# A change to a kernel

A Trainium2 kernel in raw Bass. Each change is traced through the code before it is run; then its result is given, and at the end why.

## The inputs

From the reference program:

~~~python
kernel_name = 'mk_xattn_ffn_d2_seqx_r8_fd53e4'
~~~

The reference program's inputs, by name, type and shape:

~~~text
x: float32 [4, 256, 256]
ctx_1024: float32 [4, 256, 128]
fside_BxSx2_0: float32 [4, 256, 2]
L0_xattn_in_proj_w: float32 [256, 128]
L0_xattn_conv_w: float32 [256, 1, 4]
L0_xattn_conv_b: float32 [256]
L0_xattn_x_proj_w: float32 [40, 256]
L0_xattn_dt_proj_w: float32 [256, 8]
L0_xattn_dt_proj_b: float32 [256]
L0_xattn_A_log: float32 [256, 16]
L0_xattn_D: float32 [256]
L0_ffn_w_gate: float32 [8, 256]
L0_ffn_w1: float32 [8, 704, 256]
L0_ffn_w2: float32 [8, 256, 704]
L0_ffn_w3: float32 [8, 704, 256]
L1_xattn_Wq: float32 [256, 256]
L1_xattn_Wkv: float32 [128, 512]
L1_xattn_Wout: float32 [256, 256]
L1_xattn_bout: float32 [256]
L1_ffn_ln_w: float32 [256]
L1_ffn_ln_b: float32 [256]
L1_ffn_W1: float32 [1024, 256]
L1_ffn_b1: float32 [1024]
L1_ffn_W2: float32 [256, 1024]
L1_ffn_b2: float32 [256]
~~~

## The kernel

This version passes the check below. Parts that the changes do not touch are left out, as marked.

~~~python
from contextlib import ExitStack
from functools import partial
import numpy as np
import concourse.bass as bass
from concourse import mybir
P = 128
B, L, H = 4, 256, 256
T = B * L
NT = T // P
CTX = 128
DI, NST, DTR, TAPS = 256, 16, 8, 4
ND = DI // P
PADL = L + TAPS - 1
E, I = 8, 704
IC = I // 2
KI = (I + P - 1) // P
SLOT_TILES = (2 * T + E * (P - 1)) // P
NHEAD, HD = 32, 8
HPU = 4
UNITS = B * NHEAD // HPU
HS = 32
F = 4 * H
BLK = 32
LUTN = 129
WSCALE = 256.0
SPLIT = 704
# ... lines 27 to 32 stand in the diff
I32, U32 = mybir.dt.int32, mybir.dt.uint32
ALU = mybir.AluOpType
ACT = mybir.ActivationFunctionType
AX = mybir.AxisListType
LOG1P = ((1.0093576, 1.1060659), (-0.08225361, 3.257479), (-1.4247395, 2.7021122), (-2.3216915, 0.43240824))
# ... lines 38 to 46 left out
CON, CON_N = _columns(("ident", P), ("lut", LUTN), ("lut_key", LUTN), ("expert_order", NT * E),
                      ("tile_index", SLOT_TILES + 1), ("ones", E), ("freq", NT * 8), ("rope_sign", NT * 8))
# ... lines 49 to 52 left out
def need(eng, sem, value):
    if not isinstance(value, int) or value > 0:
        eng.wait_ge(sem, value)
# ... lines 56 to 74 left out
def rounds_of(eng, count, late, step, turn, peel):
    loops = (count - peel) // turn
    for r in range(peel):
        step(r, r % turn)
    if loops:
        with eng.Fori(0, loops) as v:
            for j in range(turn):
                step(v * turn + (peel + j), (peel + j) % turn)
    for r in range(peel + loops * turn, count + late):
        step(r, r % turn)
def place_of(i):
# ... lines 86 to 91 stand in the diff
            if 0 <= r - late < count:
# ... lines 93 to 100 stand in the diff
        def sem(name):
            return ctx.enter_context(nc.semaphore(name))
        ps = ctx.enter_context(nc.psum_tensor("ps", [P, 8, 512], F32))
        xa = sb("resid", [P, NT, H])
        zrow = sb("zeros", [P, H])
        xn = sb("normed", [P, NT, H])
        ctxt = sb("ctx_t", [P, T])
        mixp = sb("mix_params", [P, MIX_N])
        dtp = sb("dt_proj", [P, DI])
        routep = sb("route_params", [P, ROUTE_N])
        cons = sb("constants", [P, CON_N])
        cons16 = sb("constants16", [P, 3 * P], F16)
        identb = sb("ident_b", [P, P], BF16)
        w1q = sb("w1_quant_t", [P, 2, F], BF16)
        w2q = sb("w2_quant_t", [P, F // P, H], BF16)
        stats = sb("stats", [P, NT, 6])
        mv = sb("mean_var", [P, NT, 2])
# ... lines 118 to 124 stand in the diff
        ang2 = sb("angles_reduced", [P, 2 * NT * 8])
        sin8 = sb("signed_sin", [P, NT * 8])
        rope_s = sb("rope_scratch", [P, H])
# ... lines 128 to 134 stand in the diff
        chunks_h = weights[:, 0:E * W13E].bitcast(F16).rearrange("p (i n two) -> p i n two", n=SPLIT, two=2)
        NSPLIT = E * W13E // SPLIT
        w2s = weights[:, E * W13E:].rearrange("p (e j n) -> p e j n", e=E, j=KI)
        class Carve:
            def __init__(self, base, at=0):
                self.base, self.at = base, at
            def __call__(self, n, dt=F32):
                words = n if dt in (F32, I32, U32) else (n + 1) // 2
# ... lines 143 to 146 left out
        def col(table, tensor, name, a=0, b=None):
            lo, hi = table[name]
            return tensor[:, lo + a:(hi if b is None else lo + b)]
        ident = col(CON, cons, "ident")
# ... lines 151 to 154 left out
        bcst = c(T, BF16)
        u = c(ND * T).rearrange("p (d t) -> p d t", d=ND)
        dts = c(ND * T).rearrange("p (d t) -> p d t", d=ND)
        dtu = c(ND * T).rearrange("p (d t) -> p d t", d=ND)
        decay = [c(T) for _ in range(4)]
        state = [c(T) for _ in range(4)]
        mixed_y = [c(T) for _ in range(ND)]
        acoef = c(ND * NST)
        c = Carve(work)
        crow = [c(T) for _ in range(2)]
        dtl = c(T)
        c2 = Carve(weights, EARLY * W13E + 16 * P)
        c2.at = EARLY * W13E + 16 * P + T // 2 + 3 * ND * T
        xpad = c2(ND * B * PADL).rearrange("p (d b l) -> p d b l", d=ND, b=B)
        conv = c2(ND * T).rearrange("p (d t) -> p d t", d=ND)
        c3 = Carve(weights, EARLY * W13E + 16 * P + T // 2 + 3 * ND * T)
        sp_abs, sp_exp, sp_relu, *sp_squares = (c3(ND * T).rearrange("p (d t) -> p d t", d=ND) for _ in range(5))
        sp_squares += [sp_abs, Carve(work, 4 * T)(ND * T).rearrange("p (d t) -> p d t", d=ND)]
        c3b = Carve(work, 3 * T)
        rem = c3b(T)
        in_x, in_mix, in_misc, in_con, in_late, in_ffnw, out_done = map(
# ... lines 176 to 188 stand in the diff
            sem, ("xproj_mm", "bc_top", "dtl_copied", "dt_mm", "sp_parts", "bc_split", "dt_ready", "a_ready"))
        b_mm, c_mm, c_copied, decay_done, drive_done, scan_done, prod_done, y_mm = map(
            sem, ("b_mm", "c_mm", "c_copied", "decay_done", "drive_done", "scan_done", "prod_done", "y_mm"))
        gate_done, gated, yt_mm, mixed = map(sem, ("gate_done", "gated", "yt_mm", "mixed"))
        xnt_mm, xnt_copied, logit_mm, picked, rank_mm = map(
            sem, ("xnt_mm", "xnt_copied", "logit_mm", "picked", "rank_mm"))
        wt_mm, wt_copied, wquant = map(sem, ("wt_mm", "wt_copied", "wquant"))
        row_in = [sem(f"row_in{i}") for i in range(HELD)]
        row_out = [sem(f"row_out{i}") for i in range(2)]
        row_mm, rowt_copied, up_mm, silu_done, h_done, ht_mm, ht_copied, down_mm, down_copied = map(
# ... lines 199 to 222 stand in the diff
        c = Carve(work)
        rt = [c(NT * E) for _ in range(12)]
        rt_lut = c(NT * LUTN)
        mask16 = c(NT * E, F16)
        small = [c(NT) for _ in range(6)]
        cum = c(4 * E)
        texp = c((SLOT_TILES + 1) * E)
        xnt_at = c.at
        xnt = c(2 * T).rearrange("p (k t) -> p k t", k=2)
        c = Carve(work, xnt_at)
        table = cons[:, CON["lut"][0]:CON["lut"][0] + H]
        xg = [c(2 * H, F16)] + [a.bitcast(F16) for a in (rope_s[:], zrow[:], table)]
        xgt = [c(4 * P, F16) for _ in range(2)]
        silu_h = [c(I) for _ in range(2)]
        hbuf = [c(KI * P) for _ in range(2)]
# ... lines 238 to 250 stand in the diff
        c = Carve(work)
        ht = [c(KI * P).rearrange("p (j s) -> p j s", j=KI) for _ in range(2)]
        yrow = [c(H) for _ in range(2)]
        assert c.at <= xnt_at
        rounded = [Carve(work, 4 * T + 64 + b * SPLIT // 2)(SPLIT, F16) for b in range(5)]
        rounded_late = Carve(mixp)(SPLIT, F16)
# ... lines 257 to 260 left out
        assert PER * SPLIT == W13E
        PIECES = [("scale", 0), ("round", 0)]
        for i in range(1, NSCAN):
            PIECES += [("scale", i), ("round", i), ("place", i - 1)]
        PIECES.append(("place", NSCAN - 1))
# ... lines 266 to 272 stand in the diff
        kst = c(UNITS * 2 * P, F16).rearrange("p (u t r) -> p u t r", u=UNITS, t=2)
        vst = c(UNITS * 2 * P).rearrange("p (u t r) -> p u t r", u=UNITS, t=2)
        rope_b = c(NT * H)
        orec = [c(4 * 2 * HPU) for _ in range(2)]
        rope_at = c.at
        rope_a = c(NT * H)
        xnt3 = c(2 * T).rearrange("p (k t) -> p k t", k=2)
# ... lines 280 to 284 left out
        c = Carve(work)
        TURN = 6
        qkt = [c(6 * P, F16) for _ in range(TURN)]
# ... lines 288 to 296 left out
        hqt = c(2 * T, BF16).rearrange("p (k t) -> p k t", k=2)
# ... lines 298 to 308 left out
        bank16 = [ps[:, b, :].bitcast(F16) for b in range(8)]
# ... lines 310 to 315 left out
        QUANT_FROM = 12
        VB, KB = (6, 7, 0, 3), (1, 2, 4, 5)
        QD = 2
        def of_units(st, t):
            return st.rearrange("p (b g) t (j r) -> p b g t j r", b=B, r=HS)[:, t // 2, :, t % 2]
        @block.sync
        def _(sp):
            sp.dma_start(ctxt[:], ctx_t).then_inc(in_mix, 16)
            sp.dma_start(mixp[:], mix).then_inc(in_mix, 16)
            sp.dma_start(dtp[96:96 + DTR, :], dt_proj).then_inc(in_mix, 16)
            sp.dma_start(xa[:], x.rearrange("(t p) h -> p t h", p=P)).then_inc(in_x, 16)
            sp.dma_start(sel, bc_select).then_inc(in_misc, 16)
            sp.dma_start(cons[:], con).then_inc(in_con, 16)
            sp.dma_start(cons16[:], con16).then_inc(in_con, 16)
            sp.dma_start(identb[:], ident_b).then_inc(in_con, 16)
            sp.dma_start(routep[:], route).then_inc(in_con, 16)
            if upto >= 2:
                def load_w13(e, loaded=in_w13):
                    sp.dma_start(w13s[:, e].rearrange("p m k n -> p (m k n)"), w13[e]).then_inc(loaded, 16)
                def load_w2(e):
                    sp.dma_start(w2s[:, e].rearrange("p j n -> p (j n)"), w2[e]).then_inc(in_w2, 16)
                for e in range(EARLY):
                    load_w13(e)
# ... lines 339 to 345 stand in the diff
                    load_w13(e, in_w13_late)
                store_normed(0)
                load_w2(0)
                store_normed(1)
                for e in range(1, E - 4):
                    load_w2(e)
                sp.wait_ge(row_in[0], 16)
# ... lines 353 to 371 stand in the diff
                sp.wait_ge(out_done, 16)
            else:
                for t in range(NT):
                    if t < LAST:
                        sp.wait_ge(f2_done, t + 1)
                    else:
                        sp.wait_ge(f2_last, t - LAST + 1)
                    sp.dma_start(out[t * P:(t + 1) * P, :], xa[:, t, :]).then_inc(out_done, 16)
                sp.wait_ge(out_done, 16 * NT)
        @block.gpsimd
        def _(pool):
# ... lines 383 to 390 left out
            def low_w(k):
                for i in range(NSCAN):
                    if ROUND_AT[i] == k:
                        pool.wait_ge(w_hi, i + 1)
                        nc.gpsimd.tensor_tensor(chunks_h[:, i, :, 1], chunks[:, i, :], rounded[i % 5], ALU.subtract) \
# ... lines 396 to 400 left out
            def split_piece(i):
# ... lines 402 to 404 left out
                nc.gpsimd.tensor_tensor(chunks_h[:, i, :, 1], chunks[:, i, :], rounded_late, ALU.subtract)                   .then_inc(w_lo, 1)
# ... lines 406 to 408 left out
            def gather_rows(i):
                if i >= HELD:
                    pool.wait_ge(row_mm, held_until(i))
                if place_of(i) == 3:
                    pool.wait_ge(gates_done, 1)
                pool.indirect_dma_start(
# ... lines 415 to 421 stand in the diff
            for i in range(NSCAN, NSPLIT):
                split_piece(i)
                if i - NSCAN < HELD - 3:
                    gather_rows(4 + i - NSCAN)
            for i in range(HELD + 1, HELD + TURNED):
                gather_rows(i)
            steps = [0]
            def rope_link(ins):
# ... lines 430 to 435 stand in the diff
            for t in range(NT):
                k = xn[:, t, :].rearrange("p (h r) -> p h r", r=HD)
                a = mixp[:, 0:H].rearrange("p (h r) -> p h r", r=HD)
# ... lines 439 to 464 stand in the diff
            pool.wait_ge(stack_zero, 2)
            def stack_q(t):
                pool.wait_ge(q_raw, (t - QD) // 2 + 1)
                q = rope_a[:, t * H:(t + 1) * H].rearrange("p (h r) -> p h r", r=HD)
                a = rope_s[:].rearrange("p (h r) -> p h r", r=HD)
                b = rope_b[:, t * H:(t + 1) * H].rearrange("p (h r) -> p h r", r=HD)
                cs = ang[:, 64 + t * 8:72 + t * 8].unsqueeze(1).broadcast_to([P, NHEAD, HD])
                sn = sin8[:, t * 8:t * 8 + 8].unsqueeze(1).broadcast_to([P, NHEAD, HD])
# ... lines 473 to 478 left out
                dst = of_units(qst, t)
                q = rope_a[:, t * H:(t + 1) * H].rearrange("p (g j r) -> p g j r", g=8, r=HD)
                nc.gpsimd.tensor_copy(dst[:, :, :, 0:8], q).then_inc(pq_step, 1)
                nc.gpsimd.tensor_copy(dst[:, :, :, 16:24], q).then_inc(pq_step, 1)
                pool.wait_ge(pq_step, 6 * (t - QD) + 6)
                nc.gpsimd.tensor_tensor(dst[:, :, :, 8:16], q, dst[:, :, :, 0:8], ALU.subtract) \
# ... lines 485 to 489 left out
            def copy_v(n, b):
                need(pool, pv_mm, n - 1)
                nc.gpsimd.tensor_copy(vu[b % 2], vst[:, bass.ds(n, 1)].rearrange("p a t r -> p (a t) r")) \
                  .then_inc(v_unit, 1)
                if isinstance(n, int) and n in (1, 3, 5):
# ... lines 495 to 499 left out
            nc.gpsimd.tensor_tensor(xa[:], xa[:], col(LATE, late_s, "bout").unsqueeze(1).broadcast_to([P, NT, H]),
                                    ALU.add).then_inc(bout_added, 1)
# ... lines 502 to 504 left out
            pool.wait_ge(bout_added, 1)
            bias_chain = [0]
            def bias_link(ins):
                bias_chain[0] += 1
                ins.then_inc(bias_step, 1)
                pool.wait_ge(bias_step, bias_chain[0])
# ... lines 511 to 515 left out
            nc.gpsimd.memset(thirty_second, 1.0 / 32).then_inc(bias_split, 1)
            def finish(t, b):
                pool.wait_ge(f2_rounded, t + 1)
                nc.gpsimd.tensor_tensor(r4[b], f2[b], xb[:, t, :], ALU.add).then_inc(f2_chain, 1)
                pool.wait_ge(f2_chain, t + 1)
                nc.gpsimd.tensor_tensor(xa[:, t, :], xa[:, t, :], r4[b], ALU.add).then_inc(f2_done, 1)
            unrolled(LAST, [(0, lambda t: finish(t, t % 2))])
        @block.tensor
        def _(pe):
# ... lines 525 to 560 left out
            def add_y(k):
# ... lines 562 to 570 left out
                for h in range(2):
                    if k == STEPS - 1:
                        pe.wait_ge(last_prod, h + 1)
# ... lines 574 to 605 left out
            def project_ctx(g, bank, first, done):
# ... lines 607 to 609 left out
                last.then_inc(done, 1)
# ... lines 611 to 648 left out
            pe.wait_ge(k_saved, NT // 2)
            pe.wait_ge(tokens_known, 1)
# ... lines 651 to 654 left out
            def turn_rows(i, b):
                pe.wait_ge(row_in[place_of(i)], 16 if i < HELD else 16 * ((i - HELD) // TURNED + 2))
# ... lines 657 to 660 left out
                last.then_inc(row_mm, 1)
# ... lines 662 to 713 left out
            pe.wait_ge(wquant, QN)
            pe.wait_ge(down_copied, SLOT_TILES)
# ... lines 716 to 733 left out
            pe.wait_ge(stacked, NT + QD)
            pe.wait_ge(q_raw, (NT - QD) // 2)
            pe.wait_ge(stack_ones, 1)
# ... lines 737 to 870 left out
            def turn_half(half):
                pe.wait_ge(hq_ready, half + 1)
# ... lines 873 to 889 left out
            pe.wait_ge(bias_split, 1)
# ... lines 891 to 921 left out
        def _(act):
            A = nc.scalar.activation
            ln_tiles = [0]
            def deviation(first=0, last=NT):
                ln_tiles[0] += last - first
                act.wait_ge(ln_mv, ln_tiles[0])
                A(sd[:, first:last], mv[:, first:last, 1], ACT.Sqrt, bias=eps_t).then_inc(ln_sd, 1)
# ... lines 929 to 935 left out
            for d in range(ND):
                act.wait_ge(conv_done, d + 1)
                A(u[:, d, :], conv[:, d, :], ACT.Silu, bias=col(MIX, mixp, "conv_b", d, d + 1)).then_inc(u_done, 1)
            act.wait_ge(ln_out, NT)
            A(xn[:], xn[:], ACT.Silu).then_inc(gate_done, 1)
# ... lines 941 to 944 left out
            A(acoef, col(MIX, mixp, "a_log"), ACT.Exp).then_inc(act_step, 1)
            act.wait_ge(act_step, 1)
# ... lines 947 to 972 left out
            def split_w(k):
                for (what, i), at in zip(PIECES, PIECE_AT):
# ... lines 975 to 980 left out
                    elif what == "round":
                        act.wait_ge(w_scaled, i + 1)
                        need(act, w_placed, i - 4)
# ... lines 984 to 992 left out
            A(sd[:, 0:1], ident[:, 0:1], ACT.Sqrt, bias=eps_t).then_inc(sqrt_ready, 1)
            def copy_normed(dst, bank, seen, steps=range(4)):
                for i in steps:
                    half, k = i // 2, i % 2
                    act.wait_ge(xnt_mm, seen + i + 1)
                    A(dst[:, k, half * 512:(half + 1) * 512], ps[:, bank + 2 * k + half, :], ACT.Copy) \
# ... lines 999 to 1006 left out
            act.wait_ge(sqrt_ready, 1)
            for half in range(2):
                deviation(half * NT // 2, (half + 1) * NT // 2)
            def round_rows(half):
                tiles = slice(half * NT // 2, (half + 1) * NT // 2)
                act.wait_ge(ln_out, NT + (half + 1) * NT // 2)
                A(xh[:, tiles, 0, :], xn[:, tiles, :], ACT.Copy).then_inc(hi_rows, 1)
            round_rows(0)
# ... lines 1015 to 1021 stand in the diff
            for g in range(NT // 2):
                act.wait_ge(k_mm, g + 1)
                A(xn[:, 2 * g:2 * g + 2, :], ps[:, KB[g], :], ACT.Copy).then_inc(k_saved, 1)
            def copy_rows(i, b):
                act.wait_ge(row_mm, i + 1)
                need(act, up_mm, 2 * i - 2)
                A(xgt[b], bank16[6][:, 0:4 * P], ACT.Copy).then_inc(rowt_copied, 1)
            def silus(i, b):
                act.wait_ge(up_mm, 2 * i + 1)
                need(act, h_done, i - 1)
                A(silu_h[b].rearrange("p (h n) -> p h n", h=2), ps[:, 0:2, 0:IC], ACT.Silu,
                  scale=1.0 / WSCALE).then_inc(silu_done, 1)
            def copy_ht(i, b):
                act.wait_ge(ht_mm, 2 * i + 1)
                need(act, down_mm, i - 1)
# ... lines 1037 to 1039 left out
            skewed(act, SLOT_TILES, [(2, copy_ht), (0, copy_rows), (1, silus)])
            if upto < 3:
                return
            def cast_tile(st, src, second, t):
                dst = of_units(st, t)
                src = src.rearrange("p (g j r) -> p g j r", g=8, r=HD)
                A(dst[:, :, :, 0:8], src, ACT.Copy).then_inc(cast_hi, 1)
                A(dst[:, :, :, second:second + 8], src, ACT.Copy).then_inc(cast_hi, 1)
            act.wait_ge(down_mm, SLOT_TILES)
            A(vst.rearrange("p u t r -> p (u t) r"), ident.unsqueeze(1).broadcast_to([P, 2 * UNITS, P]), ACT.Copy,
              scale=0.0).then_inc(vst_zero, 1)
            act.wait_ge(stack_ones, 1)
            act.wait_ge(k_roped, NT)
            for t in range(NT):
                cast_tile(kst, xn[:, t, :], 8, t)
            def stack_v(g):
                act.wait_ge(v_mm, g + 1)
                for t in range(2):
                    A(of_units(vst, 2 * g + t)[:, :, :, 0:HD],
                      ps[:, g, t * H:(t + 1) * H].rearrange("p (g j r) -> p g j r", g=8, r=HD),
# ... lines 1060 to 1091 left out
            def exps(n, b, heads):
                need(act, pv_mm, n - 1)
                for j in heads:
                    act.wait_ge(s_mm, HPU * n + (j + 1))
                    A(pexp[b % 2][:, 2 * j * L:2 * (j + 1) * L], ps[:, 4 + j % 2, :], ACT.Exp,
                      scale=float(1.0 / np.sqrt(HD))).then_inc(exp_done, 1)
# ... lines 1098 to 1128 left out
            def round_f(t, b):
                act.wait_ge(f1_mm, t + 1)
                need(act, gelu_done, t - 1)
                A(f1[b], ps[:, 2 * b:2 * b + 2, :], ACT.Copy).then_inc(f_rounded, 1)
            def gelus(t, b):
                act.wait_ge(f_rounded, t + 1)
# ... lines 1135 to 1143 left out
            def round_f2(t, b):
                act.wait_ge(f2_mm, t + 1)
                need(act, f2_done, t - 1)
                A(f2[b], ps[:, 6 + b, 0:H], ACT.Copy).then_inc(f2_rounded, 1)
# ... lines 1148 to 1151 left out
        def _(dve):
            v = nc.vector
            chain = [0]
            def link(ins):
                chain[0] += 1
                ins.then_inc(ln_chain, 1)
                dve.wait_ge(ln_chain, chain[0])
# ... lines 1159 to 1181 left out
            def ln_apply_affine(src, between, dst, weight, bias, tiles):
                ln_scale(tiles)
                for t in tiles:
                    outs[0] += 1
                    v.scalar_tensor_tensor(out=between[:, t, :], in0=src[:, t, :], scalar=mv[:, t, 0:1],
                                           in1=weight, op0=ALU.subtract, op1=ALU.mult).then_inc(ln_out, 1)
# ... lines 1188 to 1225 left out
            v.tensor_tensor(bcst[0:32, :], rem[0:32, :], bcst[0:32, :], ALU.subtract).then_inc(bc_split, 1)
# ... lines 1227 to 1247 left out
            def gate_first(k):
                if k == NST + 1:
                    dve.wait_ge(gate_done, 1)
                    dve.wait_ge(y_mm, NST)
                    v.tensor_tensor(mixed_y[0].rearrange("p (b l) -> p b l", b=B),
                                    ps[:, 6:8, :].rearrange("p a (b l) -> p (a b) l", b=2),
                                    xn[:].rearrange("p (b e) l -> p b e l", e=ND)[:, :, 0, :], ALU.mult) \
# ... lines 1255 to 1258 left out
            for h in range(2):
                st = state[(STEPS - 1) % 4][:, h * 512:(h + 1) * 512]
                v.tensor_tensor(st, st, ps[:, 4 + h, :], ALU.mult).then_inc(last_prod, 1)
            for h in range(2):
                dve.wait_ge(y_mm, STEPS + h)
                v.tensor_tensor(mixed_y[1][:, h * 512:(h + 1) * 512].rearrange("p (b l) -> p b l", b=2),
                                ps[:, 6 + h, :].rearrange("p (b l) -> p b l", b=2),
                                xn[:].rearrange("p (b e) l -> p b e l", e=ND)[:, 2 * h:2 * h + 2, 1, :], ALU.mult) \
                    .then_inc(gated, 1)
            def add_mixed(b):
                dve.wait_ge(yt_mm, b + 1)
                v.tensor_tensor(xa[:, 2 * b:2 * b + 2, :].rearrange("p a h -> p (a h)"),
                                xa[:, 2 * b:2 * b + 2, :].rearrange("p a h -> p (a h)"), ps[:, b, :], ALU.add) \
                    .then_inc(mixed, 1)
            for half in range(2):
                for b in range(2 * half, 2 * half + 2):
                    add_mixed(b)
                for b in range(2 * half, 2 * half + 2):
                    dve.wait_ge(mixed, b + 1)
                    for t in range(2 * b, 2 * b + 2):
                        ln_sums(xa, t)
# ... lines 1280 to 1282 left out
            for half in range(2):
                ln_apply(xa, xn, range(half * NT // 2, (half + 1) * NT // 2), back=1 - half)
            def rest_of_rows(half):
                tiles = slice(half * NT // 2, (half + 1) * NT // 2)
                dve.wait_ge(hi_rows, half + 1)
                v.tensor_tensor(xh[:, tiles, 1, :], xn[:, tiles, :], xh[:, tiles, 0, :], ALU.subtract) \
                    .then_inc(low_rows, 1)
            rest_of_rows(0)
# ... lines 1291 to 1300 stand in the diff
                link(v.tensor_reduce(am, amax_in, AX.X, ALU.max, apply_absolute_value=True))
                link(v.tensor_scalar(am, am, 2.0 ** -100, None, ALU.max))
                link(v.tensor_scalar(e2.bitcast(I32), am.bitcast(I32), 0x7F800000, None, ALU.bitwise_and))
                link(v.tensor_scalar(inv.bitcast(I32), e2.bitcast(I32), -1.0, float(0x7F000000 + (6 << 23)),
                                     ALU.mult, ALU.add))
                link(v.tensor_scalar(sc, e2, 1.0 / 64, None, ALU.mult))
            def mx_quant(dst, src, y, scr, nb):
# ... lines 1308 to 1312 left out
                link(v.tensor_scalar(y, y, MAGIC, -MAGIC, ALU.add, ALU.add))
                return v.scalar_tensor_tensor(out=blocks(dst), in0=blocks(y), scalar=127.0,
                                              in1=sc.unsqueeze(2).broadcast_to([P, nb, BLK]), op0=ALU.min,
                                              op1=ALU.mult)
            def quant_weights(m, step):
# ... lines 1318 to 1323 stand in the diff
                elif step == 1:
                    link(v.tensor_tensor(raw, raw, inv.unsqueeze(2).broadcast_to([P, 64, BLK]), ALU.mult))
                elif step == 2:
                    link(v.tensor_scalar(fw_raw, fw_raw, MAGIC, -MAGIC, ALU.add, ALU.add))
                else:
                    v.scalar_tensor_tensor(out=dst, in0=raw, scalar=127.0,
                                           in1=sc.unsqueeze(2).broadcast_to([P, 64, BLK]), op0=ALU.min,
                                           op1=ALU.mult).then_inc(wquant, 1)
# ... lines 1332 to 1341 left out
            link(v.tensor_tensor(v3(sh), v3(li), over(m_), ALU.subtract))
            link(v.tensor_scalar(sh, sh, -128.0, None, ALU.max))
            link(v.scalar_tensor_tensor(out=key, in0=sh, scalar=float(E), in1=col(CON, cons, "expert_order"),
# ... lines 1345 to 1357 left out
            link(v.tensor_tensor_scan(upto_, col(CON, cons, "ones"), tiles, 0.0, ALU.mult, ALU.add))
            link(v.tensor_tensor(before, upto_, tiles, ALU.subtract))
            link(v.scalar_tensor_tensor(out=v3(pe_), in0=before.unsqueeze(1).broadcast_to([P, NT, E]),
                                        scalar=float(P), in1=v3(ps[:, 3, 0:NT * E]), op0=ALU.mult, op1=ALU.add))
            pairs = work[:, 4 * NT * E:6 * NT * E]
            at_slot = work[:, 8 * NT * E:10 * NT * E]
            link(v.tensor_tensor(at_slot.rearrange("p (s n) -> p s n", s=2), pairs.rearrange("p (s n) -> p s n", s=2),
                                 pe_.unsqueeze(1).broadcast_to([P, 2, NT * E]), ALU.mult))
            link(v.tensor_reduce(slot, at_slot.rearrange("p (s e) -> p s e", e=E), AX.X, ALU.add))
            link(v.tensor_scalar(slot_tile, slot, 0.5 - P / 2, 1.0 / P, ALU.add, ALU.mult))
            link(v.tensor_scalar(slot_tile, slot_tile, MAGIC, 1.0 - MAGIC, ALU.add, ALU.add))
            link(v.scalar_tensor_tensor(out=slot_row, in0=slot_tile, scalar=-float(P), in1=slot, op0=ALU.mult,
                                        op1=ALU.add))
            def by_tile(a):
                return a.unsqueeze(2).broadcast_to([P, 2 * NT, SLOT_TILES])
            link(v.tensor_tensor(in_tile, col(CON, cons, "tile_index", 1).unsqueeze(1)
                                 .broadcast_to([P, 2 * NT, SLOT_TILES]), by_tile(slot_tile), ALU.is_equal))
            v.tensor_tensor(in_tile, in_tile, by_tile(token_id), ALU.mult).then_inc(one_hot, 1)
            for n in range(2):
                q = slice(n * NT, (n + 1) * NT)
# ... lines 1378 to 1386 stand in the diff
            link(v.tensor_tensor(tx, col(CON, cons, "tile_index").unsqueeze(2).broadcast_to([P, SLOT_TILES + 1, E]),
                                 upto_.unsqueeze(1).broadcast_to([P, SLOT_TILES + 1, E]), ALU.is_ge))
            te = rt_lut[:, 0:SLOT_TILES + 1]
            link(v.tensor_reduce(te, tx, AX.X, ALU.add))
            v.tensor_scalar(tile_expert[:], te, float(E - 1), None, ALU.min).then_inc(experts_known, 1)
            dve.wait_ge(experts_known, 1)
            lt = rt_lut.rearrange("p (t n) -> p t n", t=NT)
            link(v.tensor_tensor(lt, col(CON, cons, "lut_key").unsqueeze(1).broadcast_to([P, NT, LUTN]),
                                 k2_.unsqueeze(2).broadcast_to([P, NT, LUTN]), ALU.is_equal))
            link(v.tensor_tensor(lt, lt, col(CON, cons, "lut").unsqueeze(1).broadcast_to([P, NT, LUTN]), ALU.mult))
# ... lines 1397 to 1399 left out
            link(v.tensor_scalar(gate_w[:, 0, :], rec_, 65536.0, None, ALU.mult))
            link(v.tensor_tensor(gate_w[:, 1, :], rec_, ev, ALU.mult))
            dve.wait_ge(sin_done, 1)
            v.tensor_tensor(sin8[:], ang[:, 0:64], col(CON, cons, "rope_sign"), ALU.mult).then_inc(sin_signed, 1)
            dve.wait_ge(sin_signed, 1)
            v.memset(ev, 0.0).then_inc(gates_done, 1)
            def gate_h(i, b):
                dve.wait_ge(up_mm, 2 * i + 2)
                dve.wait_ge(silu_done, i + 1)
                need(dve, ht_mm, 2 * i - 2)
                v.tensor_tensor(hbuf[b][:, 0:I].rearrange("p (h n) -> p h n", h=2),
                                silu_h[b].rearrange("p (h n) -> p h n", h=2), ps[:, 2:4, 0:IC], ALU.mult) \
# ... lines 1412 to 1418 stand in the diff
                    if 0 <= i - QUANT_FROM - 5 * m < 4:
                        quant_weights(m, i - QUANT_FROM - 5 * m)
            skewed(dve, SLOT_TILES, [(1, gate_h), (1, quants), (2, copy_down)], peel=SLOT_TILES)
            if upto >= 3:
                dve.wait_ge(down_mm, SLOT_TILES)
                link(v.memset(kst.rearrange("p u t r -> p (u t r)").bitcast(U32), 0))
                v.memset(kst.rearrange("p u t (j r) -> p (u t j) r", r=HS)[:, :, 24:25], -1.0).then_inc(stack_ones, 1)
            def low_halves(st, src, t, seen, low):
                dst = of_units(st, t)
                dve.wait_ge(cast_hi, seen)
# ... lines 1429 to 1441 stand in the diff
                        ln_moments(range(NT // 2))
                    if t == NT // 2:
                        dve.wait_ge(stacked, NT // 2)
                        ln_apply(xa, xn, range(NT // 2))
# ... lines 1446 to 1448 left out
            dve.wait_ge(stacked, NT)
            ln_apply(xa, xn, range(NT // 2, NT))
            for t in range(QD + 1):
                if t < QD:
                    dve.wait_ge(q_mm, t // 2 + 1)
                    src = ps[:, 4 + t // 2, (t % 2) * H:(t % 2 + 1) * H].rearrange("p (h r) -> p h r", r=HD)
                    a = rope_a[:, t * H:(t + 1) * H].rearrange("p (h r) -> p h r", r=HD)
                    b = rope_b[:, t * H:(t + 1) * H].rearrange("p (h r) -> p h r", r=HD)
                    cs = ang[:, 64 + t * 8:72 + t * 8].unsqueeze(1).broadcast_to([P, NHEAD, HD])
                    sn = sin8[:, t * 8:t * 8 + 8].unsqueeze(1).broadcast_to([P, NHEAD, HD])
# ... lines 1459 to 1462 left out
                if t:
                    low_halves(qst, rope_a[:, (t - 1) * H:t * H], t - 1, 2 * NT + 2 * t, 8)
            def maxima(n, b, half):
                dve.wait_ge(mx_mm, 2 * n + (half + 1))
                rows = qst[:, bass.ds(n, 1)].rearrange("p a t (j r) -> p j (a t) r", r=HS)
                v.tensor_reduce(rows[:, 2 * half:2 * half + 2, :, 24],
                                ps[:, 2 * half:2 * half + 2, :].rearrange("p j (t k) -> p j t k", t=2),
                                AX.X, ALU.max).then_inc(mx_done, 1)
            def copy_o(n, b):
                dve.wait_ge(pv_mm, n + 1)
                v.tensor_copy(ost[:, bass.ds(n, 1), :].rearrange("p a q -> p (a q)"), ps[:, 7, 0:L]) \
# ... lines 1474 to 1476 left out
            def norm_o(g, k):
# ... lines 1478 to 1480 left out
                for t in range(2):
                    v.reciprocal(r[:, :, t, :], o[:, :, t, :, HD]).then_inc(o_rec, 1)
                for t in range(2):
                    dve.wait_ge(o_rec, 2 * (2 * g + k) + t + 1)
# ... lines 1485 to 1491 left out
            dve.wait_ge(bout_added, 1)
# ... lines 1493 to 1505 left out
            for half in range(2):
# ... lines 1507 to 1524 left out
                mx_quant(hqb[:, cols], hb[:, cols], hn.bitcast(BF16)[:, cols], [q[:, blks] for q in qs],
                         NT // 2 * H // BLK).then_inc(hq_ready, 1)
# ... lines 1527 to 1547 left out
            for t in range(LAST, NT):
                dve.wait_ge(f2_rounded, t + 1)
                link(v.tensor_tensor(r4[t % 2], f2[t % 2], xb[:, t, :], ALU.add))
                v.tensor_tensor(xa[:, t, :], xa[:, t, :], r4[t % 2], ALU.add).then_inc(f2_last, 1)
def kernel(x, ctx_1024, fside_BxSx2_0, L0_xattn_in_proj_w, L0_xattn_conv_w, L0_xattn_conv_b, L0_xattn_x_proj_w,
# ... lines 1553 to 1558 left out
    def rows(a, n):
# ... lines 1560 to 1575 left out
    before = np.triu(np.ones((P, P)), 1)
# ... lines 1577 to 1612 left out
~~~

## The check

Each version is built for the chip and then run in the instruction-level simulator with its race detector on. The run must end, and the outputs must be finite and agree with the reference within bounds. A version can fail by a data race, a semaphore race, a deadlock, NaN or inf, wrong values, a read of memory that it has not written, or a refusal by the build. The simulator fills memory that was never written with NaN and refuses most reads of bytes that still belong to an earlier tile.

## Change 1, to the kernel above

~~~diff
--- before.py
+++ after.py
@@ -27,6 +27,7 @@
 SCANNED = 3
 EPS = 1e-5
 HELD = 12
+EARLY_TILES = 9
 TURNED = 3
 MAGIC = 12582912.0
 F32, BF16, F16 = mybir.dt.float32, mybir.dt.bfloat16, mybir.dt.float16
@@ -86,6 +87,8 @@
     return i if i < HELD else i % TURNED
 def held_until(i):
     return i - HELD + 1 if i < HELD + TURNED else i - TURNED + 1
+def sent_by(i, b):
+    return sum(1 for n in range(EARLY_TILES, i) if n % 2 == b)
 def unrolled(count, stages):
     for r in range(count + max(late for late, _ in stages)):
         for late, stage in stages:
@@ -93,8 +96,9 @@
                 stage(r - late)
 def build(nc, x, ctx_t, mix, dt_proj, route, w13, w2, late, ffn_w1, ffn_w2, con, con16, bc_select, ident_b, out,
           upto=4):
-    rows16 = nc.dram_tensor("normed_rows", (T, 2 * H), F16, kind="Internal").ap()
-    expert_out = nc.dram_tensor("expert_rows", (SLOT_TILES * P, H), F32, kind="Internal").ap()
+    rows16 = nc.dram_tensor("normed_rows", (1 + T, 2 * H), F16, kind="Internal").ap()
+    expert_out = nc.dram_tensor("expert_rows", (1 + 2 * T, H), F32, kind="Internal").ap()
+    early_rows = nc.dram_tensor("early_rows", (EARLY_TILES * P, H), F32, kind="Internal").ap()
     with ExitStack() as ctx:
         def sb(name, shape, dt=F32):
             return ctx.enter_context(nc.sbuf_tensor(name, shape, dt))
@@ -118,7 +122,7 @@
         sd = sb("deviation", [P, NT])
         rs = sb("inv_deviation", [P, NT])
         gate_w = sb("gate_weights", [P, 2, NT])
-        slots_i = sb("slots", [P, 2, NT], I32)
+        dest_of = sb("dest_of_slot", [P, SLOT_TILES], I32)
         token_of = sb("token_of_slot", [P, SLOT_TILES], I32)
         tile_expert = sb("tile_expert", [P, SLOT_TILES + 1], I32)
         ang = sb("angles", [P, 2 * NT * 8])
@@ -128,7 +132,7 @@
         W13E = 2 * 2 * I
         W2E = KI * H
         weights = sb("weights", [P, E * (W13E + W2E)])
-        work = sb("work", [P, 8000])
+        work = sb("work", [P, 7992])
         w13s = weights[:, 0:E * W13E].rearrange("p (e m k n) -> p e m k n", e=E, m=2, k=2)
         w13h = weights[:, 0:E * W13E].bitcast(F16).rearrange("p (e m k n two) -> p e m k n two", e=E, m=2, k=2, two=2)
         chunks = weights[:, 0:E * W13E].rearrange("p (i n) -> p i n", n=SPLIT)
@@ -176,13 +180,13 @@
             sem, ("in_x", "in_mix", "in_misc", "in_con", "in_late", "in_ffnw", "out_done"))
         in_w13, in_w13_late, in_w2, w_scaled, w_hi, w_lo, w_placed = map(
             sem, ("in_w13", "in_w13_late", "in_w2", "w_scaled", "w_hi", "w_lo", "w_placed"))
-        last_prod, gates_done, sqrt_ready, silu_ready = map(
-            sem, ("last_prod", "gates_done", "sqrt_ready", "silu_ready"))
+        last_prod, gates_done, sqrt_ready = map(
+            sem, ("last_prod", "gates_done", "sqrt_ready"))
         hi_rows, low_rows, rows_stored, one_hot, token_mm, tokens_known, experts_known = map(
             sem, ("hi_rows", "low_rows", "rows_stored", "one_hot", "token_mm", "tokens_known", "experts_known"))
         in_ffn2 = sem("in_ffn2")
         ln_stats, ln_mv, ln_sd, ln_out, ln_chain = map(sem, ("ln_stats", "ln_mv", "ln_sd", "ln_out", "ln_chain"))
-        dve_step, act_step = sem("dve_step"), sem("act_step")
+        act_step = sem("act_step")
         zero_pad, proj_mm, proj_copied, conv_done, u_done = map(
             sem, ("zero_pad", "proj_mm", "proj_copied", "conv_done", "u_done"))
         xproj_mm, bc_top, dtl_copied, dt_mm, sp_parts, bc_split, dt_ready, a_ready = map(
@@ -199,24 +203,27 @@
             sem, ("row_mm", "rowt_copied", "up_mm", "silu_done", "h_done", "ht_mm", "ht_copied", "down_mm",
                   "down_copied"))
         gathered = [sem(f"gathered{i}") for i in range(4)]
+        row_sent = [sem(f"row_sent{i}") for i in range(2)]
+        old_in = [sem(f"old_in{i}") for i in range(2)]
+        old_out = [sem(f"old_out{i}") for i in range(2)]
         combined = sem("combined")
         stack_zero, v_copied, roped, cast_hi, stacked, q_mm, rope_tab, sin_done = map(
             sem, ("stack_zero", "v_copied", "roped", "cast_hi", "stacked", "q_mm", "rope_tab", "sin_done"))
-        k_mm, v_mm, k_saved, v_saved, k_roped, rope_step, sin_signed, stack_ones = map(
-            sem, ("k_mm", "v_mm", "k_saved", "v_saved", "k_roped", "rope_step", "sin_signed", "stack_ones"))
+        k_mm, v_mm, k_saved, k_roped, rope_step, sin_signed, stack_ones = map(
+            sem, ("k_mm", "v_mm", "k_saved", "k_roped", "rope_step", "sin_signed", "stack_ones"))
         q_raw, pq_step, stacked_late, vst_zero = map(sem, ("q_raw", "pq_step", "stacked_late", "vst_zero"))
         y_saved, skip_ready, pad_zero = sem("y_saved"), sem("skip_ready"), sem("pad_zero")
         gelu_read, f2_last = sem("gelu_read"), sem("f2_last")
         sp_exped, sp_squared = sem("sp_exped"), sem("sp_squared")
-        bout_added, bias_step, bias_split, f_rounded, fy_done, f2_rounded = map(
-            sem, ("bout_added", "bias_step", "bias_split", "f_rounded", "fy_done", "f2_rounded"))
+        bout_added, bias_step, bias_split, f_rounded, f2_rounded = map(
+            sem, ("bout_added", "bias_step", "bias_split", "f_rounded", "f2_rounded"))
         t1_mm, t1_copied, mx_mm, mx_done, s_mm, exp_done, v_unit = map(
             sem, ("t1_mm", "t1_copied", "mx_mm", "mx_done", "s_mm", "exp_done",
                   "v_unit"))
         pv_mm, o_copied, ot_mm, o_norm, at_mm, at_copied, wo_mm, attn_done = map(
             sem, ("pv_mm", "o_copied", "ot_mm", "o_norm", "at_mm", "at_copied", "wo_mm", "attn_done"))
-        o_rec, fq_chain, f2_chain, hq_ready = map(
-            sem, ("o_rec", "fq_chain", "f2_chain", "hq_ready"))
+        o_rec, f2_chain, hq_ready = map(
+            sem, ("o_rec", "f2_chain", "hq_ready"))
         hq_mm, hq_copied, f1_mm, gelu_done, fq_done, ft_mm, ft_copied, f2_mm, f2_done = map(
             sem, ("hq_mm", "hq_copied", "f1_mm", "gelu_done", "fq_done", "ft_mm", "ft_copied", "f2_mm",
                   "f2_done"))
@@ -238,13 +245,15 @@
         xh = Carve(work, c.at)(NT * 2 * H, F16).rearrange("p (t two h) -> p t two h", t=NT, two=2)
         xg += [Carve(work, c.at + n * H)(2 * H, F16) for n in range(8)]
         fw_raw = c(2 * F)
+        old = w2q[:].rearrange("p a b -> p (a b)").bitcast(F32).rearrange("p (n h) -> p n h", n=4)
         c = Carve(work, xnt_at + 2 * T)
         key16 = c(P, F16)
         token_id = c(2 * NT)
         slot, slot_tile, slot_row = (c(2 * NT) for _ in range(3))
         in_tile = c(2 * NT * SLOT_TILES, F16).rearrange("p (s i) -> p s i", s=2 * NT)
         in_row = c(2 * NT * P, F16).rearrange("p (s r) -> p s r", s=2 * NT)
-        lane = c(1)
+        lane, lane_far = c(1), c(1)
+        far = c(SLOT_TILES)
         assert c.at <= xnt_at + H + 4 * P + 2 * I + 2 * KI * P
         c = Carve(dtp)
         fw_scr = [c(64) for _ in range(4)]
@@ -266,7 +275,7 @@
         PIECE_AT = [3 + p * 28 // len(PIECES) for p in range(len(PIECES))]
         ROUND_AT = {i: PIECE_AT[p] for p, (what, i) in enumerate(PIECES) if what == "round"}
         c = Carve(weights)
-        gat = [[c(H) for _ in range(2)] for _ in range(4)]
+        gat = [c(2 * H).rearrange("p (s h) -> p s h", s=2) for _ in range(4)]
         late_s = c(LATE_N)
         late_end = c.at
         qst = c(UNITS * 2 * P, F16).rearrange("p (u t r) -> p u t r", u=UNITS, t=2)
@@ -339,7 +348,9 @@
                 def store_normed(half):
                     sp.wait_ge(low_rows, half + 1)
                     tiles = slice(half * NT // 2, (half + 1) * NT // 2)
-                    sp.dma_start(rows16[half * T // 2:(half + 1) * T // 2, :].rearrange("(t p) w -> p t w", p=P),
+                    if half == 0:
+                        sp.dma_start(rows16[0:1, :], xh[0:1, 0].rearrange("p two h -> p (two h)")).then_inc(rows_stored, 16)
+                    sp.dma_start(rows16[1 + half * T // 2:1 + (half + 1) * T // 2, :].rearrange("(t p) w -> p t w", p=P),
                                  xh[:, tiles].rearrange("p t two h -> p t (two h)")).then_inc(rows_stored, 16)
                 sp.wait_ge(yt_mm, B)
                 for e in range(EARLY, E):
@@ -353,19 +364,35 @@
                 for e in range(E - 4, E):
                     load_w2(e)
                 def store_rows(i, b):
-                    if i == HELD - 3:
-                        sp.wait_ge(row_mm, HELD)
-                        sp.dma_start(fw_raw, ffn_w1).then_inc(in_ffnw, 16)
-                    if i == QUANT_FROM + 2:
-                        sp.wait_ge(wquant, 1)
-                        sp.dma_start(fw_raw, ffn_w2).then_inc(in_ffn2, 16)
                     sp.wait_ge(down_copied, i + 1)
-                    sp.dma_start(expert_out[i * P:(i + 1) * P, :], yrow[b]).then_inc(row_out[b], 16)
-                for i in range(SLOT_TILES):
+                    sp.dma_start(early_rows[i * P:(i + 1) * P, :], yrow[b]).then_inc(row_out[b], 16)
+                def reload_rows(j):
+                    sp.wait_ge(row_out[j % 2], 16 * (j // 2 + 1))
+                    need(sp, old_out[j % 2], 16 * (j // 2))
+                    sp.dma_start(old[:, j % 2, :], early_rows[j * P:(j + 1) * P, :]).then_inc(old_in[j % 2], 16)
+                for i in range(EARLY_TILES):
                     store_rows(i, i % 2)
+                for j in range(2):
+                    reload_rows(j)
+                sp.wait_ge(row_mm, HELD)
+                sp.dma_start(fw_raw, ffn_w1).then_inc(in_ffnw, 16)
+                for j in range(2, 6):
+                    reload_rows(j)
+                sp.wait_ge(wquant, 1)
+                sp.dma_start(fw_raw, ffn_w2).then_inc(in_ffn2, 16)
+                for j in range(6, EARLY_TILES):
+                    reload_rows(j)
             if upto >= 3:
                 sp.wait_ge(down_mm, SLOT_TILES)
                 sp.dma_start(late_s, late).then_inc(in_late, 16)
+                for b in range(2):
+                    sp.wait_ge(row_sent[b], 16 * sent_by(SLOT_TILES, b))
+                for j in range(2):
+                    sp.wait_ge(old_out[j], 16 * ((EARLY_TILES + 1 - j) // 2))
+                for t in range(NT):
+                    need(sp, combined, t - 3)
+                    sp.dma_start(gat[t % 4], expert_out[1:, :].rearrange("(s t p) h -> p t s h", s=2, p=P)[:, t]) \
+                        .then_inc(gathered[t % 4], 16)
             if upto < 4:
                 sp.wait_ge([None, mixed, combined, attn_done][upto], [None, B, NT, NT][upto])
                 sp.dma_start(out.rearrange("(t p) h -> p t h", p=P), xa[:]).then_inc(out_done, 16)
@@ -415,7 +442,7 @@
                     xg[place_of(i)], None, rows16,
                     bass.IndirectOffsetOnAxis(ap=token_of[:, i:i + 1].bitcast(U32), axis=0)) \
                     .then_inc(row_in[place_of(i)], 16)
-            pool.wait_ge(rows_stored, 32)
+            pool.wait_ge(rows_stored, 48)
             pool.wait_ge(tokens_known, 1)
             for i in range(4):
                 gather_rows(i)
@@ -430,6 +457,16 @@
                 steps[0] += 1
                 ins.then_inc(rope_step, 1)
                 pool.wait_ge(rope_step, steps[0])
+            def scatter_rows(i, rows, done):
+                pool.indirect_dma_start(
+                    expert_out, bass.IndirectOffsetOnAxis(ap=dest_of[:, i:i + 1].bitcast(U32), axis=0), rows, None) \
+                    .then_inc(done, 16)
+            def scatter_fresh(i):
+                pool.wait_ge(down_copied, i + 1)
+                scatter_rows(i, yrow[i % 2], row_sent[i % 2])
+            def scatter_old(j):
+                pool.wait_ge(old_in[j % 2], 16 * (j // 2 + 1))
+                scatter_rows(j, old[:, j % 2, :], old_out[j % 2])
             pool.wait_ge(k_saved, NT // 2)
             pool.wait_ge(sin_signed, 1)
             pool.wait_ge(row_mm, 4)
@@ -439,26 +476,29 @@
                 b = table.rearrange("p (h r) -> p h r", r=HD)
                 cs = ang[:, 64 + t * 8:72 + t * 8].unsqueeze(1).broadcast_to([P, NHEAD, HD])
                 sn = sin8[:, t * 8:t * 8 + 8].unsqueeze(1).broadcast_to([P, NHEAD, HD])
+                gather_rows(HELD + TURNED + t)
+                scatter_fresh(EARLY_TILES + t)
+                scatter_old(t)
                 rope_link(nc.gpsimd.tensor_tensor(a, k, cs, ALU.mult))
                 rope_link(nc.gpsimd.tensor_tensor(b[:, :, 0::2], k[:, :, 1::2], sn[:, :, 0::2], ALU.mult))
                 rope_link(nc.gpsimd.tensor_tensor(b[:, :, 1::2], k[:, :, 0::2], sn[:, :, 1::2], ALU.mult))
                 ins = nc.gpsimd.tensor_tensor(k, a, b, ALU.add)
                 ins.then_inc(k_roped, 1)
                 pool.wait_ge(k_roped, t + 1)
-                gather_rows(HELD + TURNED + t)
-            for b in range(2):
-                pool.wait_ge(row_out[b], 16 * ((SLOT_TILES + 1 - b) // 2))
+            for j in range(NT, EARLY_TILES):
+                scatter_old(j)
+            for i in range(EARLY_TILES + NT, SLOT_TILES):
+                scatter_fresh(i)
             pool.wait_ge(down_mm, SLOT_TILES)
-            for t in range(NT):
-                need(pool, combined, t - 3)
-                for s in range(2):
-                    pool.indirect_dma_start(
-                        gat[t % 4][s], None, expert_out,
-                        bass.IndirectOffsetOnAxis(ap=slots_i[:, s, t:t + 1].bitcast(U32), axis=0),
-                        ).then_inc(gathered[t % 4], 16)
             if upto < 3:
                 return
             nc.gpsimd.memset(qst.rearrange("p u t r -> p (u t r)").bitcast(U32), 0).then_inc(stack_zero, 1)
+            pool.wait_ge(stack_ones, 1)
+            for t in range(NT):
+                dst = of_units(kst, t)
+                pool.wait_ge(cast_hi, 2 * t + 2)
+                nc.gpsimd.tensor_tensor(dst[:, :, :, 16:24], xn[:, t, :].rearrange("p (g j r) -> p g j r", g=8, r=HD),
+                                        dst[:, :, :, 0:8], ALU.subtract).then_inc(stacked, 1)
             pool.wait_ge(vst_zero, 1)
             nc.gpsimd.memset(vst.rearrange("p u t (j r) -> p (u t j) r", r=HS)[:, :, 8:9], 1.0) \
               .then_inc(stack_zero, 1)
@@ -1015,7 +1055,7 @@
             copy_normed(xnt, 4, 0)
             round_rows(1)
             act.wait_ge(sqrt_ready, 1)
-            A(sd[:, 0:1], ident[:, 0:1], ACT.Silu).then_inc(silu_ready, 1)
+            A(sd[:, 0:1], ident[:, 0:1], ACT.Silu)
             for e in range(EARLY, E):
                 scale_expert(e)
             act.wait_ge(low_rows, 2)
@@ -1291,10 +1331,11 @@
             dve.wait_ge(w_placed, NSCAN)
             v.tensor_copy(key16, col(CON, cons, "lut_key", 0, P))
             link(v.tensor_reduce(lane, before16, AX.X, ALU.add))
-            link(v.tensor_scalar(lane, lane, -1.0, P - 1.0, ALU.mult, ALU.add))
+            link(v.tensor_scalar(lane, lane, -1.0, float(P), ALU.mult, ALU.add))
+            link(v.tensor_scalar(lane_far, lane, float(T), None, ALU.add))
             for n in range(2):
-                v.tensor_scalar(token_id[:, n * NT:(n + 1) * NT], col(CON, cons, "tile_index", 0, NT), float(P), lane,
-                                ALU.mult, ALU.add)
+                v.tensor_scalar(token_id[:, n * NT:(n + 1) * NT], col(CON, cons, "tile_index", 0, NT), float(P),
+                                (lane, lane_far)[n], ALU.mult, ALU.add)
             rest_of_rows(1)
             def mx_scales(scr, amax_in):
                 am, e2, inv, sc = scr
@@ -1318,6 +1359,9 @@
                 dst = (w1q, w2q)[m].rearrange("p a b -> p (a b)").rearrange("p (n k) -> p n k", k=BLK)
                 raw = fw_raw.rearrange("p (n k) -> p n k", k=BLK)
                 _, _, inv, sc = fw_scr
+                if m == 1 and step == 3:
+                    for j in range(2):
+                        dve.wait_ge(old_out[j], 16 * ((EARLY_TILES + 1 - j) // 2))
                 if step == 0:
                     dve.wait_ge((in_ffnw, in_ffn2)[m], 16)
                     mx_scales(fw_scr, raw)
@@ -1378,9 +1422,10 @@
                 v.tensor_tensor(in_row[:, q, :], key16.unsqueeze(1).broadcast_to([P, NT, P]),
                                 slot_row[:, q].unsqueeze(2).broadcast_to([P, NT, P]), ALU.is_equal) \
                     .then_inc(one_hot, 1)
-            v.tensor_copy(slots_i.rearrange("p s t -> p (s t)"), slot)
             dve.wait_ge(token_mm, 1)
-            v.tensor_copy(token_of[:], ps[:, 7, 0:SLOT_TILES]).then_inc(tokens_known, 1)
+            link(v.tensor_scalar(far, ps[:, 7, 0:SLOT_TILES], T + 0.5, float(T), ALU.is_gt, ALU.mult))
+            v.tensor_tensor(token_of[:], ps[:, 7, 0:SLOT_TILES], far, ALU.subtract).then_inc(tokens_known, 1)
+            v.tensor_copy(dest_of[:], ps[:, 7, 0:SLOT_TILES])
             for b in range(2):
                 v.memset(hbuf[b][:, I:KI * P], 0.0).then_inc(pad_zero, 1)
             tx = texp.rearrange("p (i e) -> p i e", e=E)
@@ -1412,7 +1457,10 @@
                     .then_inc(h_done, 1)
             def copy_down(i, b):
                 dve.wait_ge(down_mm, i + 1)
-                need(dve, row_out[b], (i // 2) * 16 if isinstance(i, int) else (i - b) * 8)
+                if i - 2 < EARLY_TILES:
+                    need(dve, row_out[b], (i // 2) * 16)
+                else:
+                    dve.wait_ge(row_sent[b], 16 * sent_by(i - 1, b))
                 v.tensor_scalar(yrow[b], ps[:, 7, 0:H], 1.0 / WSCALE, None, ALU.mult).then_inc(down_copied, 1)
             def quants(i, b):
                 for m in range(QN):
@@ -1429,13 +1477,12 @@
                 v.tensor_tensor(dst[:, :, :, low:low + 8], src.rearrange("p (g j r) -> p g j r", g=8, r=HD),
                                 dst[:, :, :, 0:8], ALU.subtract).then_inc(stacked, 1)
             for t in range(NT):
-                dve.wait_ge(gathered[t % 4], 32 * (t // 4 + 1))
-                link(v.scalar_tensor_tensor(out=xa[:, t, :], in0=gat[t % 4][0], scalar=gate_w[:, 0, t:t + 1],
+                dve.wait_ge(gathered[t % 4], 16 * (t // 4 + 1))
+                link(v.scalar_tensor_tensor(out=xa[:, t, :], in0=gat[t % 4][:, 0, :], scalar=gate_w[:, 0, t:t + 1],
                                             in1=xa[:, t, :], op0=ALU.mult, op1=ALU.add))
-                v.scalar_tensor_tensor(out=xa[:, t, :], in0=gat[t % 4][1], scalar=gate_w[:, 1, t:t + 1],
+                v.scalar_tensor_tensor(out=xa[:, t, :], in0=gat[t % 4][:, 1, :], scalar=gate_w[:, 1, t:t + 1],
                                        in1=xa[:, t, :], op0=ALU.mult, op1=ALU.add).then_inc(combined, 1)
                 if upto >= 3:
-                    low_halves(kst, xn[:, t, :], t, 2 * t + 2, 16)
                     dve.wait_ge(combined, t + 1)
                     ln_sums(xa, t)
                     if t == NT // 2 - 1:
~~~

### Trace

**Step 1. Hunks in order.**
- Constants: `EARLY_TILES = 9` and helper `sent_by`.
- DRAM: `rows16` gains row 0, `expert_out` becomes 1+2T rows, `early_rows` is new.
- SBUF: `slots_i` becomes `dest_of` [P,23] int32; `work` goes from 8000 to 7992 words.
- Semaphores: five dropped (`silu_ready`, `dve_step`, `v_saved`, `fy_done`, `fq_chain`), six added (`row_sent`, `old_in`, `old_out`, two each).
- Carves: `old` over `w2q`; `lane_far` and `far`; `gat` regrouped as [P,2,H].
- SP: extra store of row 0, early stores, reloads, and plain combine loads in place of Pool gathers.
- Pool: `rows_stored` 48, scatters, gather moved to the loop head, `kst` low halves taken over.
- ACT: Silu warm-up loses its increment.
- DVE: 1-based ids, `far`, `token_of`, `dest_of`, new waits in `quant_weights` and `copy_down`, `gathered` at 16 per tile, `low_halves(kst)` removed.

**Step 2. Space and names.** T=1024, NT=8, SLOT_TILES=3064//128=23. `slots_i` took 64 B and `dest_of` takes 92 B (96 if rounded to 32); `work` gives back 32 B. No growth. Every changed unpack matches its name count: 3, 7, 5 and 3. No printed line uses a dropped semaphore. In `work`, `xnt_at` = 768+1032+32+48+32+192 = 2104. The token carve starts at 4152 and reaches 5488, then 5490 with both lanes and 5513 with `far`. The assert limit is 2104+256+512+1408+1536 = 5816. `xh`, the late `xg` and `fw_raw` end at 7864, below 7992. Part of the attention carves over `work` is left out.

**Step 3. Ids.** The old lane was p, so the new lane is p+1 and `lane_far` is p+1025. `token_id` runs 1..1024 and 1025..2048. Does fp16 `in_tile` hold 2048? Integers up to 2048 are exact in fp16, so yes. A padding slot sums to 0. `far` is 1024 where the id exceeds 1024.5, so `token_of` is 0..1024. Row 1+token of `rows16` holds that token, and row 0 holds finite values from `xh[0:1, 0]`. `dest_of` = 1+s·1024+token matches `expert_out[1:, :]` viewed as (s t p). The links cover `lane`, `lane_far` and `far`; each op has one PSUM tensor input.

**Step 4. Is `dest_of` safe without an increment?** It reads bank 7 after `tokens_known`, one of the counts that PE waits for. `turn_rows` lands in bank 6 (`bank16[6]`). Down projection writes bank 7, but it follows `ht_copied`, `ht_mm` and `h_done`, and `gate_h(0)` sits behind the copy on DVE. The PE lines themselves are omitted. Pool reads `dest_of` after `down_copied` ≥ 10. The Trainium skill gives VectorE a strict FIFO queue, and the linked DVE operations plus later increments come after this copy.

**Step 5. Row store.** Half 0 adds 16+16 and half 1 adds 16, giving 48, Pool's new wait. Only the full total is used there, so shared increments cannot satisfy it early. The `xg` aliases of `xh` are filled after it.

**Step 6. `yrow` reuse.** `copy_down(9)` waits `row_out[1]` ≥ 64, tiles 1,3,5,7. `copy_down(10)` waits `row_out[0]` ≥ 80, tiles 0..8 even. `copy_down(11)` needs `sent_by(10,1)` = 1, tile 9. `copy_down(12)` needs tile 10. `copy_down(22)` needs `sent_by(21,0)` = 6, tiles 10..20. One transfer per parity is in flight, so 16-step counts identify it.

**Step 7. `old` slots.** `w2q` has 2048 bf16 = 1024 fp32 words, fitting n=4, h=256. Reload 2 waits `old_out[0]` ≥ 16; reload 8 waits ≥ 64, which includes scatter 6. Scatter 8 waits `old_in[0]` ≥ 80. Before `w2q` is quantised, DVE waits 80 and 64: five even and four odd scatters. Each DRAM reload follows its store's `row_out`.

**Step 8. Can Pool, SP and DVE block in a ring?** At t=0 Pool gathers row 15 (`row_mm` ≥ 13), scatters 9 (`down_copied` ≥ 10), then old 0. Rows through 14 are already requested. SP needs only nine down copies and `row_mm` 12 to load `ffn_w1`; `quants(12)` runs at DVE turn 13, after `copy_down(10)`. Reload 5 needs scatter 3, in Pool turn 3, which needs `down_copied` 13, DVE turn 14. Reload 6 needs `wquant` 1 from `quants(15)`, DVE turn 16. Pool reaches old 6 only at t=6.
The tightest point is `quants(20)` at DVE turn 21, waiting for old 8. Pool gets there after fresh 16, produced at DVE turn 18, and gather 22, needing `row_mm` 20. `copy_down(18)` at turn 20 needs fresh 16, inside Pool turn 7 and before old 8. No ring on the printed lines. Pool then sends 8 old and 17..22 fresh.

**Step 9. Combine loads.** SP waits `row_sent` for seven transfers per parity and all nine `old_out`, then loads [P,2,H]. `gathered` rises 16 per load and DVE waits 16·(t//4+1). Load 4 waits `combined` ≥ 1, freeing `gat[0]`. `down_mm` precedes overwriting weights.

**Step 10. Moved `kst` halves.** Pool waits `stack_ones` and `cast_hi` 2t+2, then reads `xn`, which it rotated itself under `k_roped`. DVE overwrites `xn` tiles 0..3 after `stacked` 4, and 4..7 after 8. Its own `qst` increments follow `stacked` ≥ 8, so increments from two engines do not mix below that wait. ACT's casts need `stack_ones` and `k_roped`, not Pool's later memset. All operands are SBUF.

**Step 11. Do scatters collide in DRAM?** Padding slots all target row 0. Within one transfer the Trainium skill says one duplicate's data lands. Tiles 21 and 22 use different `row_sent` semaphores and may overlap; both can carry padding. That is an unordered write to row 0, but every read begins at `expert_out[1:, :]`, and live ids are unique. Values cannot suffer. Whether the detector counts this write pair from indirect destinations is not shown, so it remains the main hazard rather than a closed item.

**Step 12. Weighing.** No value fault, ring or space fault follows from the printed lines. The riskiest access is the overlapping scatter into row 0; `expert_out[1:, :]` closes its effect on values, and the semaphore totals close the reads of live rows. A race report on that row is the leading alternative. The forecast is a pass with moderate confidence.

Verdict before the run: it passes the check (chance of passing: 66 in 100).

### Result

The version failed with a data race.

~~~text
RaceCondition: Single-core race (core 0)
WRITE(expert_rows) without proper synchronization with prior op WRITE(expert_rows) that updates row_sent0 to 32, but this WRITE only waited on row_sent0 >= 16. Both are SDMA packets (numbered per (queue, engine) ring, over the whole run, in the order their producers registered them): prior is packets on SWDGE queue 0 (qPoolDynamic) engines 8,9,10,11,12,13,14,15 (#25 on engine 0); current is packets on SWDGE queue 0 (qPoolDynamic) engines 8,9,10,11,12,13,14,15 (#26 on engine 0): the two DMAs spray these bytes over their engines differently (or the simulator does not know which engine moves whic [cut]
Prior Instruction I-549 :  PL DMACopy out=[dt.float32@expert_rows_set:[[256, 2049], [1, 256]]] in=[dt.float32@work_set+1536:[[7992, 128], [1, 256]], dt.uint32@dest_of_slot_set+12:[[23, 128], [1, 1]], R[Pool_last_index_547]] queue=qPoolDynamic mode=Copy oob_is_err=True cce_op=AluOpType.bypass single_packet=False ant_dge_precooked=False  update:S[row_sent0]+=16
Current Instruction I-553 :  PL DMACopy out=[dt.float32@expert_rows_set:[[256, 2049], [1, 256]]] in=[dt.float32@w2_quant_t_set+256:[[1024, 128], [1, 256]], dt.uint32@dest_of_slot_set+3:[[23, 128], [1, 1]], R[Pool_last_index_551]] queue=qPoolDynamic mode=Copy oob_is_err=True cce_op=AluOpType.bypass single_packet=False ant_dge_precooked=False  update:S[old_out1]+=16
~~~

## Trying a fix

Step 11 names it: row 0 of `expert_rows`. Prior is tile 12, `dest_of` column 12, raising `row_sent0` to 32; current is `scatter_old(3)`, column 3, `old_out1`, with only tile 10's 16 waited. Each scatter must complete before Pool issues another, fresh or old; the message is cut.

~~~diff
--- before.py
+++ after.py
@@ -465,7 +465,9 @@
                 pool.wait_ge(down_copied, i + 1)
                 scatter_rows(i, yrow[i % 2], row_sent[i % 2])
+                pool.wait_ge(row_sent[i % 2], 16 * sent_by(i + 1, i % 2))
             def scatter_old(j):
                 pool.wait_ge(old_in[j % 2], 16 * (j // 2 + 1))
                 scatter_rows(j, old[:, j % 2, :], old_out[j % 2])
+                pool.wait_ge(old_out[j % 2], 16 * (j // 2 + 1))
             pool.wait_ge(k_saved, NT // 2)
             pool.wait_ge(sin_signed, 1)
~~~

`sent_by(13, 0)` is 2, so tile 12 is waited at 32 before `scatter_old(3)` issues; old 3 is waited at 32 on `old_out[1]`. Every later scatter is ordered the same way. The waits need only transfers already issued, so they add no ring, space or semaphore. Duplicate padding rows inside one scatter remain; row 0 is never read, so they harm no value. A later fault that the race hid in the combine or attention part is the main doubt. Chance of passing: 82 in 100.

The patched version passed the check.

The run confirms that a completion wait after every scatter, fresh or old, clears the race (not run on a chip). That cures it and needs no new semaphore. "row 0" comes from the ids, since the message names no row: live ids are unique, so no other row can be shared. Which tiles carry padding is known only when the kernel runs, so any two scatters may meet there, although a pair that does not would need no order. Given up is the overlap of each scatter with the Pool work issued after it, such as the other scatters, later gathers and rope work. A gather issued before a scatter may still be in flight beside it. No run tested one wait alone.

## Why change 1 failed

The rule is the checker's: two scatters that write the same bytes need a completion wait or an explicit Pool drain between them, even on one SWDGE queue. Before the change, SP stored tile i at its own rows of `expert_out`, so no two stores met. The Trainium skill says that DMAs on the same engine or queue are not ordered, so the overlap is real on a chip. By the ids only row 0 is shared, and it is never read, so no value is harmed.

The trace in hindsight. Step 11 found the mechanism, padding slots of two scatters meeting in row 0, but left its status open, and step 12 forecast a pass. Two unordered writes to the same memory are a data race whatever is read later.

Step 11's example was "Tiles 21 and 22". The loop already prints `scatter_fresh(EARLY_TILES + t)` directly before `scatter_old(t)`, with different completion semaphores and only an `old_in` wait between them. Steps 6 and 7 checked each semaphore family for buffer reuse and never compared destinations across families. The patched version waits across both.

Step 12's "closes its effect on values" holds, but it answers a question about values and not about ordering. The counts in steps 6, 8 and 9 hold on recount.

To carry over. When scatters send unused slots to one dummy row, check that for any two that can both carry such a slot, the later one is issued only after a wait for the full completion of the earlier one, directly or through a chain of waits, or after an explicit Pool drain between them, whichever semaphores they use. A dummy row that is never read protects the values, not the race check.
